# A change to a kernel

A Trainium2 kernel in Tile. Each change is traced through the code before it is run; then its result is given, and at the end why.

## The inputs

The reference program's inputs, by name, type and shape:

~~~text
x: float32 [1, 128, 256]
ctx_768: float32 [1, 12544, 192]
L0_xattn_Wq: float32 [256, 256]
L0_xattn_bq: float32 [256]
L0_xattn_Wk: float32 [192, 256]
L0_xattn_bk: float32 [256]
L0_xattn_Wv: float32 [192, 256]
L0_xattn_bv: float32 [256]
L0_xattn_W1: float32 [256, 512]
L0_xattn_b1: float32 [512]
L0_xattn_W2: float32 [512, 256]
L0_xattn_b2: float32 [256]
L0_attn_c_attn_w: float32 [256, 768]
L0_attn_c_attn_b: float32 [768]
L0_attn_c_proj_w: float32 [256, 256]
L0_attn_c_proj_b: float32 [256]
L0_ffn_Wg: float32 [256, 8]
L0_ffn_bg: float32 [8]
L0_ffn_W1: float32 [8, 256, 1024]
L0_ffn_b1: float32 [8, 1024]
L0_ffn_W2: float32 [8, 1024, 256]
L0_ffn_b2: float32 [8, 256]
L1_xattn_Wq: float32 [256, 1024]
L1_xattn_Wk: float32 [192, 1024]
L1_xattn_Wv: float32 [192, 1024]
L1_xattn_Wo: float32 [1024, 256]
L1_xattn_bo: float32 [256]
L1_attn_W: float32 [256, 256]
L1_ffn_router_kernel_DE: float32 [256, 8]
L1_ffn_kernel_gating_EDF: float32 [8, 256, 512]
L1_ffn_kernel_up_EDF: float32 [8, 256, 512]
L1_ffn_kernel_down_EFD: float32 [8, 512, 256]
~~~

## The kernel

This version passes the check below. Parts that the changes do not touch are left out, as marked.

~~~python
from contextlib import ExitStack, contextmanager
import concourse.bass as bass
import concourse.tile as tile
from concourse import mybir
from concourse.masks import make_identity
from concourse._compat import with_exitstack
F32 = mybir.dt.float32
AF = mybir.ActivationFunctionType
ALU = mybir.AluOpType
AX = mybir.AxisListType
P = 128
D = 256
C = 192
SK = 12544
NH = 16
NE = 8
KB = 512
SB = 1024
RING = 27
EPS = 1e-5
ROW_BV, ROW_XB2, ROW_AV, ROW_PROJ, ROW_BO, ROW_BG = 0, 256, 512, 768, 1024, 1280
ROWS = 1288
COL_BQ, COL_BK, COL_XB1, COL_AQK, COL_B1 = 0, 2, 4, 8, 12
COLS = 76
@with_exitstack
def perceiver(ctx: ExitStack, tc: tile.TileContext, a: dict, out: bass.AP):
    nc = tc.nc
    const = ctx.enter_context(tc.tile_pool(name="const", bufs=1))
    ring = ctx.enter_context(tc.tile_pool(name="ring", bufs=RING))
    xp = ctx.enter_context(tc.tile_pool(name="xp", bufs=2))
    small = ctx.enter_context(tc.tile_pool(name="small", bufs=4))
    banks = {}
    @contextmanager
    def psum_pool(name, w):
        with tc.tile_pool(name=name, bufs=2, space=bass.MemoryType.PSUM) as pool:
            banks["pool"], banks["w"] = pool, w
            yield pool
    def ps_s(name):
        return banks["pool"].tile([P, 2, KB], F32, tag="s", name=name)
    def ps_w(name):
        return banks["pool"].tile([P, KB], F32, tag="w", name=name, bufs=banks["w"])
    def slot(name):
        return ring.tile([P, 2 * KB], F32, tag="p", name=name)
    def slot_weight(name, ap):
        k, n = ap.shape
        t = slot(name)[:, : (k // P) * n].rearrange("p (c n) -> p c n", n=n)
        nc.sync.dma_start(t, ap.rearrange("(c p) n -> p c n", p=P))
        return t
    ps_wide, ps_t, ps_mm = ps_s, ps_w, ps_w
    x = xp.tile([P, D], F32, tag="x", name="x0")
    nc.sync.dma_start(x, a["x"][0])
    def weight(pool, name, ap, tag=None):
        k, n = ap.shape
        t = pool.tile([P, k // P, n], F32, tag=tag or name, name=name)
        nc.sync.dma_start(t, ap.rearrange("(c p) n -> p c n", p=P))
        return t
    def context_weight(pool, name, ap):
        n = ap.shape[1]
        lo = pool.tile([P, n], F32, tag=name + "_lo", name=name + "_lo")
        hi = pool.tile([P, n], F32, tag=name + "_hi", name=name + "_hi")
        nc.sync.dma_start(lo, ap[0:P, :])
        nc.sync.dma_start(hi[0:64, :], ap[P:C, :])
        nc.sync.dma_start(hi[64:P, :], ap[P:C, :])
        return lo, hi
    ident = const.tile([P, P], F32, name="ident")
    make_identity(nc, ident)
    ones = const.tile([P, P], F32, name="ones")
    nc.gpsimd.memset(ones, 1.0)
    headmask = const.tile([P, 8], F32, name="headmask")
# ... lines 70 to 78 left out
    parity = const.tile([P, 2], F32, name="parity")
# ... lines 80 to 83 left out
    causal = const.tile([P, P], F32, name="causal")
# ... lines 85 to 89 left out
    rank = const.tile([P, NE], F32, name="rank")
    for e in range(NE):
        nc.gpsimd.memset(rank[:, e : e + 1], float(NE - e))
    eps = const.tile([P, 1], F32, name="eps")
    nc.gpsimd.memset(eps, EPS)
    rows = const.tile([1, ROWS], F32, name="rows")
    cols = const.tile([P, COLS], F32, name="cols")
    nc.sync.dma_start(cols, a["cols"])
    nc.sync.dma_start(rows, a["rows"])
    def add_row(ps, off, n, start=False, rows=rows):
        nc.tensor.matmul(ps, ones[0:1, :], rows[0:1, off : off + n], start=start, stop=True)
    def layernorm(x, name):
        stats = small.tile([P, nc.vector.BN_STATS_DIM], F32, tag="bnst", name=name + "_st")
        nc.vector.bn_stats(stats, x)
        mv = small.tile([P, nc.vector.BN_AGGR_DIM], F32, tag="bnmv", name=name + "_mv")
        nc.vector.bn_aggr(mv, stats)
        std = small.tile([P, 1], F32, tag="std", name=name + "_std")
        nc.scalar.activation(std, mv[:, 1:2], AF.Sqrt, bias=eps)
        rstd = small.tile([P, 1], F32, tag="rstd", name=name + "_rstd")
        nc.vector.reciprocal(rstd, std)
        xn = xp.tile([P, D], F32, tag="xn", name=name)
        nc.vector.tensor_scalar(xn, x, mv[:, 0:1], rstd, ALU.subtract, ALU.mult)
        return xn, transposed(xp, xn, 2, name + "T", tag="xnT")
    def transposed(pool, t, n, name, tag):
        tT = pool.tile([P, n, P], F32, tag=tag, name=name)
        for g in range(0, n, 4):
            m = min(4, n - g)
            pt = ps_t(f"{name}_ps{g}")
            for i in range(m):
                nc.tensor.transpose(pt[:, i * P : (i + 1) * P], t[:, (g + i) * P : (g + i + 1) * P], ident)
            nc.vector.tensor_copy(tT[:, g : g + m, :].rearrange("p c n -> p (c n)"), pt[:, : m * P])
        return tT
    def residual(x, ps, name):
        y = xp.tile([P, D], F32, tag="x", name=name)
        nc.vector.tensor_tensor(y, ps, x, ALU.add)
        return y
    def block_diagonal(pool, qT, chunk, qbd):
        nc.vector.tensor_tensor(
            qbd[:, 8 * chunk : 8 * chunk + 8, :],
            qT.unsqueeze(1).to_broadcast([P, 8, P]),
            headmask.unsqueeze(2).to_broadcast([P, 8, P]),
            ALU.mult,
        )
    def normalised(pool, acc, hd, name):
        rden = small.tile([P, NH], F32, tag="rden", name=name + "_rden")
        nc.vector.reciprocal(rden, acc[:, :, hd])
        o = pool.tile([P, NH, hd], F32, tag="o", name=name)
        nc.vector.tensor_tensor(
            o, acc[:, :, 0:hd], rden.unsqueeze(2).to_broadcast([P, NH, hd]), ALU.mult
        )
        return o.rearrange("p h d -> p (h d)")
    NS = (SK + SB - 1) // SB
    def load_context(pool, name, s, bufs):
        k0 = s * SB
        n = min(SB, SK - k0)
        h = n // 2
        lo = pool.tile([P, SB], F32, tag="ctx_lo", name=name + "_lo", bufs=bufs)
        hi = pool.tile([P, SB // 2], F32, tag="ctx_hi", name=name + "_hi", bufs=bufs)
        nc.sync.dma_start(lo[:, :n], a["ctxT"][0:P, k0 : k0 + n])
        for r in range(2):
            nc.sync.dma_start(
                hi[64 * r : 64 * r + 64, :h], a["ctxT"][P:C, k0 + r * h : k0 + (r + 1) * h]
            )
        return lo, hi, h
    def project_keys(name, wk, cx, j):
        lo, hi, h = cx
        ps = [ps_w(f"{name}_{r}") for r in range(2)]
        js = slice(j * P, (j + 1) * P)
        def tiled():
            for r in range(2):
                rs = slice(64 * r, 64 * r + 64)
                nc.tensor.matmul(ps[r][:, :h], wk[1][rs, js], hi[rs, :h], start=True, stop=False)
        def whole(r):
            nc.tensor.matmul(ps[r][:, :h], wk[0][:, js], lo[:, r * h : (r + 1) * h], start=False, stop=True)
        return ps, tiled, whole
    def project_values(name, wv, cx, j):
        lo, hi, h = cx
        ps = [ps_w(f"{name}_{r}") for r in range(2)]
        js = slice(j * P, (j + 1) * P)
        def tiled():
            for kc in range(h // P):
                ks = slice(kc * P, (kc + 1) * P)
                for r in range(2):
                    rs = slice(64 * r, 64 * r + 64)
                    nc.tensor.matmul(
                        ps[r][:, ks], hi[rs, ks], wv[1][rs, js], start=(kc == 0), stop=False,
                        skip_group_check=True,
                    )
        def whole(r):
            for kc in range(h // P):
                nc.tensor.matmul(
                    ps[r][:, kc * P : (kc + 1) * P], lo[:, r * h + kc * P : r * h + (kc + 1) * P],
                    wv[0][:, js], start=False, stop=True, skip_group_check=True,
                )
        return ps, tiled, whole
    def turned(name, src):
        pt = ps_w(name)
        m = src.shape[1]
        for i in range(m):
            nc.tensor.transpose(pt[:, i * P : (i + 1) * P], src[:, i, :], ident)
        return pt[:, : m * P].rearrange("p (m q) -> p m q", q=P)
    def rowed(name, src, n):
        pt = ps_w(name)
        nc.tensor.transpose(pt[0:n, 0:P], src, ident)
        r = small.tile([n, P], F32, tag="rowed", name=name + "_r", bufs=2)
        nc.vector.tensor_copy(r, pt[0:n, 0:P])
        return r
    def spread_row(dst, rows_of, e):
        n = rows_of.shape[0]
        nc.tensor.matmul(dst, ident[0:n, e : e + 1].to_broadcast([n, P]), rows_of, start=True, stop=True)
    def evacuated(i, dst, src):
        if i:
            nc.scalar.copy(dst, src)
        else:
            nc.vector.tensor_copy(dst, src)
    def router(logits, name):
        nmax = small.tile([P, 1], F32, tag="r_nmax", name=name + "_nmax")
        nc.vector.tensor_reduce(nmax, logits, AX.X, ALU.max, negate=True)
        pr = small.tile([P, NE], F32, tag="r_e", name=name + "_e")
        nc.scalar.activation(pr, logits, AF.Exp, bias=nmax)
        tot = small.tile([P, 1], F32, tag="r_tot", name=name + "_tot")
        nc.vector.tensor_reduce(tot, pr, AX.X, ALU.add)
        rtot = small.tile([P, 1], F32, tag="r_rtot", name=name + "_rtot")
        nc.vector.reciprocal(rtot, tot)
        prob = small.tile([P, NE], F32, tag="r_p", name=name + "_p")
        nc.vector.tensor_scalar(prob, pr, rtot, None, ALU.mult)
        best = []
        for i in range(2):
            m = small.tile([P, 1], F32, tag=f"r_m{i}", name=f"{name}_m{i}")
            nc.vector.tensor_reduce(m, prob, AX.X, ALU.max)
            at = small.tile([P, NE], F32, tag=f"r_at{i}", name=f"{name}_at{i}")
            nc.vector.scalar_tensor_tensor(at, prob, m, rank, ALU.is_equal, ALU.mult)
            first = small.tile([P, 1], F32, tag=f"r_first{i}", name=f"{name}_first{i}")
            nc.vector.tensor_reduce(first, at, AX.X, ALU.max)
            oh = small.tile([P, NE], F32, tag=f"r_oh{i}", name=f"{name}_oh{i}")
            nc.vector.tensor_scalar(oh, at, first, None, ALU.is_equal)
            best.append((m, oh))
            if i == 0:
                rest = small.tile([P, NE], F32, tag="r_rest", name=name + "_rest")
# ... lines 229 to 231 left out
    def combined(best, ws, scale, name):
        w = small.tile([P, NE], F32, tag="r_w", name=name + "_w")
        nc.vector.tensor_scalar(w, best[0][1], ws[0], None, ALU.mult)
        w2 = small.tile([P, NE], F32, tag="r_w2", name=name + "_w2")
        nc.vector.scalar_tensor_tensor(w2, best[1][1], ws[1], w, ALU.mult, ALU.add)
        w3 = small.tile([P, NE], F32, tag="r_w3", name=name + "_w3")
        nc.vector.tensor_scalar(w3, w2, scale, None, ALU.mult)
        return w3
    with tc.tile_pool(name="l0w", bufs=1) as lw:
# ... lines 241 to 243 left out
        with psum_pool("ps0", 2) as pp, tc.tile_pool(name="l0x", bufs=1) as work:
            AHEAD, LAG = 4, 13
            NV = 5
            sbs = [(j, s) for j in range(2) for s in range(NS)]
            groups = [(m, g) for m, (j, s) in enumerate(sbs) for g in range(min(SB, SK - s * SB) // 256)]
            per_octet = len(groups) // 2
            first = [t % per_octet % 10 == 0 for t in range(len(groups))]
            last = [t + 1 == len(groups) or first[t + 1] for t in range(len(groups))]
            range_of, start_of = [], []
            for t in range(len(groups)):
                if first[t]:
                    start_of.append(t)
                range_of.append(len(start_of) - 1)
            kTs, ps, mx, folded, rows_of, spreads, kept, os, deferred = {}, {}, {}, {}, {}, {}, {}, {}, {}
            vs = [work.tile([P, 8, 152], F32, name=f"x0_v{i}") for i in range(NV)]
            for v in vs:
                nc.gpsimd.memset(v, 1.0)
            NR = len(start_of)
            accs = work.tile([P, NR, 8, 17], F32, name="x0_accs")
            negmax = work.tile([P, NR, 8], F32, name="x0_negmax")
            ctxs = {}
            _, xnT = layernorm(x, "ln0")
            pb = ps_mm("bvb_ps")
            add_row(pb[:, :D], ROW_BV, D, start=True)
            bvb = work.tile([P, D], F32, name="bvb")
            nc.vector.tensor_copy(bvb, pb[:, :D])
            qz = work.tile([P, 2, 2, P], F32, name="x0_qz")
            for j in range(2):
# ... lines 272 to 276 left out
                qT = work.tile([P, P], F32, tag="qT", name=f"x0_qT{j}", bufs=2)
# ... lines 278 to 280 left out
                for u in range(2):
                    nc.vector.tensor_scalar(qz[:, j, u, :], qT, parity[:, u : u + 1], None, ALU.mult)
            def pieces(t):
                if t >= len(groups):
                    return []
                m, g = groups[t]
                j, s = sbs[m]
                if g == 0:
                    ctxs[m] = load_context(work, f"x0_ctx{m}", s, 2)
                    kTs[m] = work.tile([P, SB], F32, tag="kT", name=f"x0_kT{m}", bufs=3)
                lo, hi, h = ctxs[m]
                v = vs[m % NV]
                bias = cols[:, COL_BK + j : COL_BK + j + 1]
                work_of = {"k": ([], [], []), "v": ([], [], [])}
                def keys_out(r, src):
                    nc.vector.tensor_scalar(kTs[m][:, r * h : (r + 1) * h], src[:, :h], bias, None, ALU.add)
                def values_out(r, src):
                    n = h // P
                    nc.vector.tensor_copy(
                        v[:, r * n : (r + 1) * n, 0:136].rearrange("p k (h d) -> p k h d", d=17)[:, :, :, 0:16],
                        src[:, :h].rearrange("p (k h d) -> p k h d", h=8, d=16),
                    )
                def first_half(kind, make, w, evacuate):
                    unit = make(f"x0_{kind}{m}", w, ctxs[m], j)
                    tiled, whole, out = work_of[kind]
                    tiled.append(unit[1])
                    whole.append(lambda: unit[2](0))
                    out.append(lambda: evacuate(0, unit[0][0]))
                    deferred[m, kind] = lambda: unit[2](1), lambda: evacuate(1, unit[0][1])
                def second_half(kind):
                    for part, f in zip(work_of[kind][1:], deferred.pop((m, kind))):
                        part.append(f)
                short = s == NS - 1
                if g == 0:
                    first_half("k", project_keys, xwk, keys_out)
                if g == 1 or short:
                    second_half("k")
                if g == 2 or short:
                    first_half("v", project_values, xwv, values_out)
                if g == 3 or short:
                    second_half("v")
                return [f for kind in "kv" for part in work_of[kind] for f in part]
            def scores(t):
                m, g = groups[t]
                st = [ps_s(f"x0_s{t}_{k}") for k in range(2)]
                for c in range(2):
                    ks = slice((2 * g + c) * P, (2 * g + c + 1) * P)
                    for i in range(4):
                        rs = slice(32 * i, 32 * i + 32)
                        nc.tensor.matmul(
                            st[i // 2][:, i % 2, 256 * c : 256 * c + 256], kTs[m][rs, ks],
                            qz[rs, sbs[m][0]].rearrange("p u q -> p (u q)"), start=True, stop=True,
                        )
                return st
            def keep(t, st, e):
                b = range_of[t]
                ps[t] = [slot(f"x0_p{t}_{k}") for k in range(2)]
                if t == start_of[b] + 1:
                    mx[b] = work.tile([P, 2, 2, KB], F32, tag="mx", name=f"x0_mx{b}")
                late = e is not None and e - start_of[range_of[e]] < 3
                for k in range(2):
                    nc.scalar.copy(ps[t][k], st[k].rearrange("p a n -> p (a n)"))
                    if e is not None and not late:
                        exponent(e, k)
                    if first[t]:
                        continue
                    m = mx[b][:, 1 - k]
                    old = ps[t - 1][1 - k].rearrange("p (a n) -> p a n", a=2) if t == start_of[b] + 1 else m
                    nc.vector.tensor_tensor(m, st[1 - k], old, ALU.max)
                if late:
                    for k in range(2):
                        exponent(e, k)
            def fold(b):
                folded[b] = work.tile([P, 2, 2, 256], F32, tag="folded", name=f"x0_folded{b}")
                for k in (1, 0):
                    nc.vector.tensor_reduce(
                        folded[b][:, k], mx[b][:, k].rearrange("p a (c n) -> p a n c", c=2), AX.X, ALU.max
                    )
            def range_maximum(b):
                for k in (1, 0):
                    pt = turned(f"x0_mt{b}_{k}", folded[b][:, k].rearrange("p a (u q) -> p (a u) q", q=P))
                    nc.vector.tensor_reduce(
                        negmax[:, b].rearrange("p (u i) -> p i u", u=2)[:, 2 * k : 2 * k + 2],
                        pt.rearrange("p (a u) q -> p a u q", u=2), AX.X, ALU.max, negate=True,
                    )
            def range_rows(b):
                rows_of[b] = rowed(f"x0_nt{b}", negmax[:, b], 8)
            def range_spread(b):
                kept[b] = pp.tile([P, 2, 256], F32, tag="m", name=f"x0_m{b}", bufs=1)
                pbs = [ps_w(f"x0_mb{b}").rearrange("p (a n) -> p a n", a=2), kept[b]]
                for k in range(2):
                    for i in range(2):
                        for u in range(2):
                            spread_row(pbs[k][:, i, u * P : (u + 1) * P], rows_of[b], 4 * u + 2 * k + i)
                return pbs
            def range_spread_out(b, pbs):
                spreads[b] = work.tile([P, 2, 2, 256], F32, tag="spread", name=f"x0_spread{b}")
                for k in range(2):
                    n = 2 - k
                    nc.scalar.copy(spreads[b][:, k, :n], pbs[k][:, :n])
            def shares(t):
                return (2, 1) if t + LAG - 1 < len(groups) else (2, 0)
            def shift(engine, t, k, banks, by):
                if banks.stop > banks.start:
                    v = ps[t][k].rearrange("p (a c n) -> p a c n", a=2, c=2)[:, banks]
                    n = banks.stop - banks.start
                    engine.tensor_tensor(v, v, by[:, banks].unsqueeze(2).to_broadcast([P, n, 2, 256]), ALU.add)
            def shifted_gpsimd(t):
                for k in range(2):
                    shift(nc.gpsimd, t, k, slice(0, shares(t)[k]), spreads[range_of[t]][:, k])
            def shifted_vector(t):
                shift(nc.vector, t, 1, slice(shares(t)[1], 2), kept[range_of[t]])
            def exponent(t, k):
                nc.scalar.activation(ps[t][k], ps[t][k], AF.Exp)
            def attend(t):
                m, g = groups[t]
                b = range_of[t]
                if first[t]:
                    os[b] = pp.tile([P, KB], F32, tag="o", name=f"x0_o{b}", bufs=1)
                p = ps.pop(t)
                v = vs[m % NV]
                for c in range(2):
                    for u in range(2):
                        for i in range(4):
                            n0 = KB * (i % 2) + 256 * c + P * u
                            nc.tensor.matmul(
                                os[b][32 * i : 32 * i + 32, u * P : (u + 1) * P],
                                v[:, 2 * g + c, 17 * (2 * i + u) : 17 * (2 * i + u) + 32],
                                p[i // 2][:, n0 : n0 + P],
                                start=(first[t] and c == 0 and u == 0), stop=(last[t] and c == 1),
                                skip_group_check=True,
                            )
            def collected(b):
                oT = work.tile([P, 2, P], F32, tag="oT", name=f"x0_oT{b}", bufs=1)
                nc.vector.tensor_copy(oT.rearrange("p u q -> p (u q)"), os.pop(b)[:, 0:256])
                return oT
            def gather(b, oT):
                pt = turned(f"x0_ot{b}", oT)
                nc.vector.tensor_copy(
                    accs[:, b].rearrange("p (u i) d -> p u i d", u=2),
                    pt.rearrange("p u (i d) -> p u i d", i=4)[:, :, :, 0:17],
                )
            with tc.manual_schedule():
                for t in range(AHEAD):
                    for f in pieces(t):
                        f()
                oTs = {}
                for t in range(len(groups) + LAG + 1):
                    live = t < len(groups)
                    e = t - LAG + 1
                    if not 0 <= e < len(groups):
                        e = None
                    st = scores(t) if live else None
                    ended = t >= 1 and t - 1 < len(groups) and last[t - 1]
                    if 2 <= t < len(groups) + 2 and last[t - 2]:
                        range_rows(range_of[t - 2])
                    if LAG <= t < len(groups) + LAG:
                        attend(t - LAG)
                    if e is not None:
                        shifted_gpsimd(e)
                        if first[e]:
                            shifted_vector(e)
                    if live:
                        keep(t, st, e)
                    elif e is not None:
                        for k in range(2):
                            exponent(e, k)
                    if ended:
                        fold(range_of[t - 1])
                    spread = None
                    if t - LAG + 2 in start_of:
                        b = range_of[t - LAG + 2]
                        spread = range_spread(b)
                        range_spread_out(b, spread)
                    if LAG <= t < len(groups) + LAG and last[t - LAG]:
                        oTs[range_of[t - LAG]] = collected(range_of[t - LAG])
                    for f in pieces(t + AHEAD):
                        f()
                    if t - LAG + 2 < len(groups) and t - LAG + 2 >= 0 and not first[t - LAG + 2]:
                        shifted_vector(t - LAG + 2)
                    if t > LAG and last[t - LAG - 1]:
                        b = range_of[t - LAG - 1]
                        gather(b, oTs.pop(b))
                    if ended:
                        range_maximum(range_of[t - 1])
                nr = NR // 2
                acc = work.tile([P, 2, 8, 17], F32, name="x0_acc")
                allneg = small.tile([P, 2, 8], F32, tag="allneg", name="x0_allneg")
                by_octet = negmax.rearrange("p (j b) h -> p j b h", j=2)
                nc.vector.tensor_reduce(allneg, by_octet.rearrange("p j b h -> p j h b"), AX.X, ALU.min)
                fall = work.tile([P, 2, nr, 8], F32, name="x0_fall")
                nc.vector.tensor_tensor(
                    fall, allneg.unsqueeze(2).to_broadcast([P, 2, nr, 8]), by_octet, ALU.subtract
                )
                nc.scalar.activation(fall, fall, AF.Exp)
                nc.vector.tensor_tensor(
                    accs, accs, fall.rearrange("p j b h -> p (j b) h").unsqueeze(3).to_broadcast([P, NR, 8, 17]),
                    ALU.mult,
                )
                for j in range(2):
                    nc.vector.tensor_reduce(
                        acc[:, j].rearrange("p h d -> p (h d)"),
                        accs[:, j * nr : (j + 1) * nr].rearrange("p b h d -> p (h d) b"), AX.X, ALU.add,
                    )
            xw1 = slot_weight("xw1", a["L0_xattn_W1"])
# ... lines 486 to 489 left out
            for j in range(2):
                rden = small.tile([P, 8], F32, tag="rden", name=f"x0_rden{j}")
                nc.vector.reciprocal(rden, acc[:, j, :, 16])
                nc.vector.tensor_tensor(
                    om[:, j * P : (j + 1) * P].rearrange("p (i u d) -> p u i d", u=2, d=16),
                    acc[:, j].rearrange("p (u i) d -> p u i d", u=2)[:, :, :, 0:16],
                    rden.rearrange("p (u i) -> p u i", u=2).unsqueeze(3).to_broadcast([P, 2, 4, 16]), ALU.mult,
                )
            o = slot("x0_o")[:, :D]
# ... lines 499 to 519 left out
        with tc.tile_pool(name="l0a", bufs=1) as work:
            _, xnT = layernorm(x, "ln1")
            qbd = work.tile([P, NH, P], F32, tag="qbd", name="a0_qbd")
            kT = work.tile([P, 2, P], F32, name="a0_kT")
            for j in range(4):
# ... lines 525 to 530 left out
                if j < 2:
                    qT = work.tile([P, P], F32, tag="qT", name=f"a0_qT{j}", bufs=2)
# ... lines 533 to 540 left out
            v = work.tile([P, NH, 17], F32, name="a0_v")
            nc.gpsimd.memset(v[:, :, 16:17], 1.0)
            nc.vector.tensor_copy(v[:, :, 0:16], pv[:, :D].rearrange("p (h d) -> p h d", d=16))
            acc = work.tile([P, NH, 17], F32, name="a0_acc")
            for g in range(2):
# ... lines 546 to 548 left out
                sm = work.tile([P, 8, P], F32, tag="sm", name=f"a0_sm{g}", bufs=2)
                nc.vector.tensor_tensor(sm, st, causal.unsqueeze(1).to_broadcast([P, 8, P]), ALU.add)
                nmax = small.tile([P, 8], F32, tag="a_nmax", name=f"a0_nmax{g}")
                nc.vector.tensor_reduce(nmax, sm, AX.X, ALU.max, negate=True)
                sh = work.tile([P, 8, P], F32, tag="sh", name=f"a0_sh{g}", bufs=2)
                nc.vector.tensor_tensor(sh, sm, nmax.unsqueeze(2).to_broadcast([P, 8, P]), ALU.add)
                p = work.tile([P, 8, P], F32, tag="ap", name=f"a0_p{g}", bufs=2)
# ... lines 556 to 572 left out
    lw = ctx.enter_context(tc.tile_pool(name="l1w", bufs=1))
# ... lines 574 to 576 left out
    with tc.tile_pool(name="l0f", bufs=2) as work:
# ... lines 578 to 580 left out
        _, xnT = layernorm(x, "ln2")
# ... lines 582 to 586 left out
        den = small.tile([P, 1], F32, tag="den", name="f0_den")
        nc.vector.tensor_scalar(den, best[0][0], best[1][0], 1e-6, ALU.add, ALU.add)
        rden = small.tile([P, 1], F32, tag="rden1", name="f0_rden")
        nc.vector.reciprocal(rden, den)
        we = combined(best, (best[0][0], best[1][0]), rden, "f0")
        for e in range(NE):
            w1 = [slot_weight(f"f0_w1_{e}_{c}", a["L0_ffn_W1"][e, c * P : (c + 1) * P]) for c in range(2)]
            w2 = [slot_weight(f"f0_w2_{e}_{c}", a["L0_ffn_W2"][e, c * 512 : (c + 1) * 512]) for c in range(2)]
            st = ps_wide(f"f0_h{e}").rearrange("p a (b n) -> p (a b) n", n=P)
            for f in range(8):
                for c in range(2):
                    nc.tensor.matmul(
                        st[:, f, :], w1[c][:, 0, f * P : (f + 1) * P], xnT[:, c, :], start=(c == 0), stop=(c == 1)
                    )
            hb = work.tile([P, 8, P], F32, tag="hb", name=f"f0_hb{e}")
            b1 = cols[:, COL_B1 + 8 * e : COL_B1 + 8 * e + 8]
            nc.vector.tensor_tensor(hb, st, b1.unsqueeze(2).to_broadcast([P, 8, P]), ALU.add)
            hT = work.tile([P, 8, P], F32, tag="hT", name=f"f0_hT{e}")
            nc.scalar.activation(hT, hb, AF.Gelu_apprx_tanh)
# ... lines 606 to 609 left out
            y = xp.tile([P, D], F32, tag="x", name=f"x3_{e}")
            nc.vector.scalar_tensor_tensor(y, py[:, :D], we[:, e : e + 1], x, ALU.mult, ALU.add)
            x = y
    with tc.tile_pool(name="l1x", bufs=1) as work:
        ywk = context_weight(work, "ywk", a["L1_xattn_Wk"])
        ywv = context_weight(work, "ywv", a["L1_xattn_Wv"])
        PASSES, LAG = NH // 2, NS + 1
        periods = [(j, s) for j in range(PASSES) for s in range(NS)]
        NP = len(periods)
        ctxs, kTs, vs, ps, mx, sums, spreads, os = {}, {}, {}, {}, {}, {}, {}, {}
        folded, negm, rows_of = {}, {}, {}
        _, xnT = layernorm(x, "ln3")
        ywq = [slot_weight(f"ywq{c}", a["L1_xattn_Wq"][c * P : (c + 1) * P]) for c in range(2)]
        qT = work.tile([P, 8, P], F32, name="x1_qT")
        for g in range(2):
# ... lines 625 to 632 left out
            nc.vector.tensor_scalar(
                qT[:, 4 * g : 4 * g + 4, :].rearrange("p j n -> p (j n)"), pq, 0.125, None, ALU.mult
            )
        oT = work.tile([P, 8, P], F32, name="x1_oT")
        def tiles_of(s):
            n = min(SB, SK - s * SB) // P
            return [(0, 4), (4, 4)] if n == 8 else [(0, n)]
        def context(t):
            ctxs[t] = load_context(work, f"x1_ctx{t}", (t + 1) % NS, 2)
        def keys(t):
            j, s = periods[t]
            kTs[t] = work.tile([P, SB], F32, tag="kT", name=f"x1_kT{t}", bufs=2)
            cx = ctxs[t - 1]
            h = cx[2]
            pk, tiled, whole = project_keys(f"x1_k{t}", ywk, cx, j)
            def out(r):
                dst = kTs[t][:, r * h : (r + 1) * h]
                if r:
                    nc.scalar.copy(dst, pk[r][:, :h])
                else:
                    nc.vector.tensor_copy(dst, pk[r][:, :h])
            return tiled, whole, out
        def values(t):
            j, s = periods[t]
            vs[t] = work.tile([P, 8, P], F32, tag="v", name=f"x1_v{t}", bufs=3)
            cx = ctxs[t + LAG - 2]
            n = cx[2] // P
            pv, tiled, whole = project_values(f"x1_v{t}", ywv, cx, j)
            def out(r):
                nc.scalar.copy(
                    vs[t][:, r * n : (r + 1) * n, :].rearrange("p k d -> p (k d)"), pv[r][:, : n * P]
                )
            return tiled, whole, out
        def scores(t):
            j, s = periods[t]
            sts = []
            for i, (c0, n) in enumerate(tiles_of(s)):
                st = ps_s(f"x1_s{t}_{i}")
                for c in range(n):
                    ks = slice((c0 + c) * P, (c0 + c + 1) * P)
                    for u in range(2):
                        rs = slice(64 * u, 64 * u + 64)
                        nc.tensor.matmul(
                            st[:, u, c * P : (c + 1) * P], kTs[t][rs, ks], qT[rs, j, :], start=True, stop=True
                        )
                sts.append(st[:, :, : n * P])
            return sts
        def scores_kept(p, n):
            return p.rearrange("p (a n) -> p a n", a=2)[:, :, : n * P]
        def keep(t, sts, between=None):
            j, s = periods[t]
            ps[t] = [slot(f"x1_p{t}_{i}") for i in range(len(sts))]
            if s == 0:
                mx[j] = work.tile([P, 2, KB], F32, tag="mx", name=f"x1_mx{j}")
            def copy(i):
                nc.scalar.copy(scores_kept(ps[t][i], sts[i].shape[2] // P), sts[i])
            def maximum(i):
                n = sts[i].shape[2] // P
                if s == 0 and i == 0:
                    return
                old = scores_kept(ps[t][0], 4) if s == 0 else mx[j][:, :, : n * P]
                nc.vector.tensor_tensor(mx[j][:, :, : n * P], sts[i], old, ALU.max)
            copy(0)
            if between is not None:
                between()
            if len(sts) == 2:
                maximum(1)
                copy(1)
            maximum(0)
        def fold(j):
            folded[j] = work.tile([P, 2, P], F32, tag="folded", name=f"x1_folded{j}")
            nc.vector.tensor_reduce(folded[j], mx[j].rearrange("p a (c q) -> p a q c", q=P), AX.X, ALU.max)
        def pass_maximum(j):
            pt = turned(f"x1_mt{j}", folded[j])
            negm[j] = small.tile([P, 2], F32, tag="negm", name=f"x1_negm{j}")
            nc.vector.tensor_reduce(negm[j], pt, AX.X, ALU.max, negate=True)
        def pass_rows(j):
            rows_of[j] = rowed(f"x1_nt{j}", negm[j], 2)
        def pass_spread(j):
            spreads[j] = work.tile([P, 2, P], F32, tag="spread", name=f"x1_spread{j}", bufs=2)
            pb = ps_w(f"x1_mb{j}")
            for u in range(2):
                spread_row(pb[:, u * P : (u + 1) * P], rows_of[j], u)
            nc.scalar.copy(spreads[j].rearrange("p u q -> p (u q)"), pb[:, : 2 * P])
        def shifted(t):
            j, s = periods[t]
            for p, (c0, n) in zip(ps[t], tiles_of(s)):
                v = p.rearrange("p (a c q) -> p a c q", a=2, q=P)[:, :, :n, :]
                engine = nc.gpsimd if j < PASSES - 1 else nc.vector
                engine.tensor_tensor(
                    v, v, spreads[j].unsqueeze(2).to_broadcast([P, 2, n, P]), ALU.add
                )
        def exponents(t):
            j, s = periods[t]
            for p, (c0, n) in zip(ps[t], tiles_of(s)):
                v = scores_kept(p, n)
                nc.scalar.activation(v, v, AF.Exp)
        def attend(t):
            j, s = periods[t]
            o = ps_w(f"x1_o{t}")
            total = sum(n for c0, n in tiles_of(s))
            for p, (c0, n) in zip(ps[t], tiles_of(s)):
                for c in range(n):
                    for u in range(2):
                        us = slice(64 * u, 64 * u + 64)
                        n0 = KB * u + c * P
                        nc.tensor.matmul(
                            o[us, 0:P], vs[t][:, c0 + c, us], p[:, n0 : n0 + P], start=(c0 + c == 0),
                            stop=(c0 + c == total - 1), skip_group_check=True,
                        )
            return o
        def added(t, i):
            j, s = periods[t]
            tiles = tiles_of(s)
            if i >= len(tiles):
                return
            p, n = ps[t][i], tiles[i][1]
            if j == PASSES - 1:
                if s == 0 and i == 0:
                    sums[j] = work.tile([P, 2, KB], F32, tag="wide", name=f"x1_sums{t}")
# ... lines 753 to 758 left out
            part = work.tile([P, 2, P], F32, tag="part", name=f"x1_part{t}_{i}", bufs=3)
# ... lines 760 to 763 left out
            total = work.tile([P, 2, P], F32, tag="sums", name=f"x1_sums{t}_{i}", bufs=2)
            nc.gpsimd.tensor_tensor(total, sums[j], part, ALU.add)
            sums[j] = total
        def attended(t, o):
            j, s = periods[t]
            if s == 0:
                os[j] = work.tile([P, P], F32, tag="o", name=f"x1_oacc{j}", bufs=2)
                nc.vector.tensor_copy(os[j], o[:, 0:P])
            else:
                nc.vector.tensor_tensor(os[j], o[:, 0:P], os[j], ALU.add)
        def pass_end(j):
            pd = ps_w(f"x1_den{j}")
            n = sums[j].shape[2] // P
            for c in range(n):
                for u in range(2):
                    nc.tensor.matmul(
                        pd[64 * u : 64 * u + 64, 0:P], ones[:, 0:64], sums[j][:, u, c * P : (c + 1) * P],
                        start=(c == 0), stop=(c == n - 1), skip_group_check=True,
                    )
            nc.vector.reciprocal(pd[:, 0:P], pd[:, 0:P])
            nc.vector.tensor_tensor(oT[:, j, :], os[j], pd[:, 0:P], ALU.mult)
        with tc.manual_schedule():
# ... lines 786 to 792 left out
            for t in range(NP + LAG):
# ... lines 794 to 827 left out
                def evicted():
                    k[2](1)
                    for r in range(2):
                        v[2](r)
                if short:
                    for f in (k, v):
                        for r in range(2):
                            f[1](r)
                if live:
                    keep(t, sts, evicted if short else None)
                if end:
                    fold(periods[t][0])
                if late:
                    exponents(e)
                if short:
                    k[2](0)
                elif k and v:
                    for r in range(2):
                        k[1](r)
                    for r in range(2):
                        k[2](r)
                if end:
                    pass_maximum(periods[t][0])
                if o is not None:
                    if end:
                        added(before, 1)
                    del ps[before]
                if v and not short:
                    for r in range(2):
                        v[1](r)
                    for r in range(2):
                        v[2](r)
                if end:
                    pass_rows(periods[t][0])
                if 0 < before and periods[before - 1][1] == NS - 1:
                    pass_end(periods[before - 1][0])
            pass_end(PASSES - 1)
        ywo = [slot_weight(f"ywo{i}", a["L1_xattn_Wo"][512 * i : 512 * i + 512]) for i in range(2)]
        py = ps_mm("x1_py")
        for j in range(8):
            nc.tensor.matmul(py[:, :D], oT[:, j, :], ywo[j // 4][:, j % 4, :], start=(j == 0), stop=False)
        add_row(py[:, :D], ROW_BO, D)
        x = residual(x, py[:, :D], "x4")
    with tc.tile_pool(name="l1a", bufs=1) as work:
# ... lines 872 to 875 left out
        wsum = work.tile([P, D], F32, name="a1_wsum")
        nc.scalar.copy(wsum, pc[:, :D])
        ps = ps_mm("a1_ps")
        for c in range(2):
            nc.tensor.matmul(ps[:, :P], xnT[:, c, :], xnT[:, c, :], start=(c == 0), stop=(c == 1))
        nmax = small.tile([P, 1], F32, tag="s_nmax", name="a1_nmax")
        nc.vector.tensor_reduce(nmax, ps[:, :P], AX.X, ALU.max, negate=True)
        nb = small.tile([P, 1], F32, tag="s_nb", name="a1_nb")
        nc.vector.tensor_scalar(nb, nmax, 1.0 / 16.0, None, ALU.mult)
        ex = work.tile([P, P], F32, name="a1_e")
        nc.scalar.activation(ex, ps[:, :P], AF.Exp, bias=nb, scale=1.0 / 16.0)
        tot = small.tile([P, 1], F32, tag="s_tot", name="a1_tot")
        nc.vector.tensor_reduce(tot, ex, AX.X, ALU.add)
        rtot = small.tile([P, 1], F32, tag="s_rtot", name="a1_rtot")
        nc.vector.reciprocal(rtot, tot)
        pr = work.tile([P, P], F32, name="a1_p")
        nc.vector.tensor_scalar(pr, ex, rtot, None, ALU.mult)
        vac = work.tile([P, P], F32, name="a1_vac")
        nc.vector.scalar_tensor_tensor(vac, pr, 0.01, pr, ALU.is_lt, ALU.mult)
        vs = small.tile([P, 1], F32, tag="s_vs", name="a1_vs")
        nc.vector.tensor_reduce(vs, vac, AX.X, ALU.add)
        sp = work.tile([P, P], F32, name="a1_sp")
        nc.vector.tensor_tensor(sp, pr, vac, ALU.subtract)
        ss = small.tile([P, 1], F32, tag="s_ss", name="a1_ss")
        nc.vector.tensor_reduce(ss, sp, AX.X, ALU.add)
        ss1 = small.tile([P, 1], F32, tag="s_ss1", name="a1_ss1")
        nc.vector.tensor_scalar(ss1, ss, 1e-9, None, ALU.add)
        rs = small.tile([P, 1], F32, tag="s_rs", name="a1_rs")
        nc.vector.reciprocal(rs, ss1)
        spn = work.tile([P, P], F32, name="a1_spn")
# ... lines 906 to 910 left out
        vs1 = small.tile([P, 1], F32, tag="s_vs1", name="a1_vs1")
        nc.vector.tensor_scalar(vs1, vs, 0.01, None, ALU.mult)
        y = xp.tile([P, D], F32, tag="x", name="x5")
        nc.vector.scalar_tensor_tensor(y, wsum, vs1, x, ALU.mult, ALU.add)
        x = y
    with tc.tile_pool(name="l1f", bufs=2) as work:
        _, xnT = layernorm(x, "ln5")
# ... lines 918 to 921 left out
        dif = small.tile([P, 1], F32, tag="dif", name="f1_dif")
        nc.vector.tensor_tensor(dif, best[1][0], best[0][0], ALU.subtract)
        e2 = small.tile([P, 1], F32, tag="e2", name="f1_e2")
        nc.scalar.activation(e2, dif, AF.Exp)
        den = small.tile([P, 1], F32, tag="den", name="f1_den")
        nc.vector.tensor_scalar(den, e2, 1.0, None, ALU.add)
        rden = small.tile([P, 1], F32, tag="rden1", name="f1_rden")
        nc.vector.reciprocal(rden, den)
        we = combined(best, (1.0, e2), rden, "f1")
        for e in range(NE):
# ... lines 932 to 941 left out
            act = work.tile([P, 512], F32, tag="act", name=f"f1_act{e}")
            nc.scalar.activation(act, st[:, 0, :], AF.Silu)
            fuse = work.tile([P, 4, P], F32, tag="fuse", name=f"f1_fuse{e}")
# ... lines 945 to 948 left out
            y = xp.tile([P, D], F32, tag="x", name=f"x6_{e}")
# ... lines 950 to 952 left out
_AS_GIVEN = [
# ... lines 954 to 958 left out
def kernel(**inputs):
# ... lines 960 to 983 left out
    for name, v in lay.items():
        v = np.ascontiguousarray(v)
        arrays[f"in_{name}_dram"] = v
        aps[name] = nc.dram_tensor(
            f"in_{name}_dram", v.shape, mybir.dt.from_np(v.dtype), kind="ExternalInput"
        ).ap()
    out = nc.dram_tensor("out_0_dram", (1, P, D), F32, kind="ExternalOutput").ap()
# ... lines 991 to 995 left out
~~~

## The check

Each version is built for the chip and then run in the instruction-level simulator with its race detector on. The run must end, and the outputs must be finite and agree with the reference within bounds. A version can fail by a data race, a semaphore race, a deadlock, NaN or inf, wrong values, a read of memory that it has not written, or a refusal by the build. The simulator fills memory that was never written with NaN and refuses most reads of bytes that still belong to an earlier tile. Tile gives a tile its slot at its first write; tiles of one tag take their slots in the order in which the code first writes them, while other ready work may be reordered; a deadlock over slots is found when the kernel is built. The race detector takes semaphore waits and drains, with what follows from them, as order. Queue order serves between TensorE's matmuls and transposes, except in the row-tile case below; on another engine it does not order a compute instruction's write after an earlier compute instruction's read, whatever the distance. It also counts as data races, when nothing orders them, two engines on one PSUM bank and 32-partition quadrant, reads included; two matmuls from different row tiles of one tiling mode into one bank and quadrant; and two Pool instructions in which different Q7 cores both read or both write the same 16 partitions, the cores being counted from each operand's start partition. A wait on an engine's compute instruction covers its earlier compute instructions. Most reads of SBUF or PSUM bytes last written under another tensor's name are refused, padding included.

## Change 1, to the kernel above

~~~diff
--- before.py
+++ after.py
@@ -182,21 +182,13 @@
                     wv[0][:, js], start=False, stop=True, skip_group_check=True,
                 )
         return ps, tiled, whole
-    def turned(name, src):
-        pt = ps_w(name)
+    def turned(pt, src):
         m = src.shape[1]
         for i in range(m):
             nc.tensor.transpose(pt[:, i * P : (i + 1) * P], src[:, i, :], ident)
         return pt[:, : m * P].rearrange("p (m q) -> p m q", q=P)
-    def rowed(name, src, n):
-        pt = ps_w(name)
-        nc.tensor.transpose(pt[0:n, 0:P], src, ident)
-        r = small.tile([n, P], F32, tag="rowed", name=name + "_r", bufs=2)
-        nc.vector.tensor_copy(r, pt[0:n, 0:P])
-        return r
-    def spread_row(dst, rows_of, e):
-        n = rows_of.shape[0]
-        nc.tensor.matmul(dst, ident[0:n, e : e + 1].to_broadcast([n, P]), rows_of, start=True, stop=True)
+    def spread_column(dst, col):
+        nc.tensor.transpose(dst, col.to_broadcast([P, P]), ident)
     def evacuated(i, dst, src):
         if i:
             nc.scalar.copy(dst, src)
@@ -254,7 +246,7 @@
                 if first[t]:
                     start_of.append(t)
                 range_of.append(len(start_of) - 1)
-            kTs, ps, mx, folded, rows_of, spreads, kept, os, deferred = {}, {}, {}, {}, {}, {}, {}, {}, {}
+            kTs, ps, mx, folded, spreads, kept, os, deferred = {}, {}, {}, {}, {}, {}, {}, {}
             vs = [work.tile([P, 8, 152], F32, name=f"x0_v{i}") for i in range(NV)]
             for v in vs:
                 nc.gpsimd.memset(v, 1.0)
@@ -332,46 +324,41 @@
                             qz[rs, sbs[m][0]].rearrange("p u q -> p (u q)"), start=True, stop=True,
                         )
                 return st
-            def keep(t, st, e):
+            def keep(t, st):
                 b = range_of[t]
                 ps[t] = [slot(f"x0_p{t}_{k}") for k in range(2)]
                 if t == start_of[b] + 1:
                     mx[b] = work.tile([P, 2, 2, KB], F32, tag="mx", name=f"x0_mx{b}")
-                late = e is not None and e - start_of[range_of[e]] < 3
                 for k in range(2):
                     nc.scalar.copy(ps[t][k], st[k].rearrange("p a n -> p (a n)"))
-                    if e is not None and not late:
-                        exponent(e, k)
                     if first[t]:
                         continue
                     m = mx[b][:, 1 - k]
                     old = ps[t - 1][1 - k].rearrange("p (a n) -> p a n", a=2) if t == start_of[b] + 1 else m
                     nc.vector.tensor_tensor(m, st[1 - k], old, ALU.max)
-                if late:
-                    for k in range(2):
-                        exponent(e, k)
             def fold(b):
                 folded[b] = work.tile([P, 2, 2, 256], F32, tag="folded", name=f"x0_folded{b}")
                 for k in (1, 0):
-                    nc.vector.tensor_reduce(
-                        folded[b][:, k], mx[b][:, k].rearrange("p a (c n) -> p a n c", c=2), AX.X, ALU.max
-                    )
+                    m = mx[b][:, k].rearrange("p a (c n) -> p a c n", c=2)
+                    nc.vector.tensor_tensor(folded[b][:, k], m[:, :, 0], m[:, :, 1], ALU.max)
+            def bank_m(name):
+                return pp.tile([P, KB], F32, tag="m", name=name, bufs=1)
             def range_maximum(b):
                 for k in (1, 0):
-                    pt = turned(f"x0_mt{b}_{k}", folded[b][:, k].rearrange("p a (u q) -> p (a u) q", q=P))
+                    pt = bank_m(f"x0_mt{b}_1") if k else ps_w(f"x0_mt{b}_0")
+                    pt = turned(pt, folded[b][:, k].rearrange("p a (u q) -> p (a u) q", q=P))
                     nc.vector.tensor_reduce(
                         negmax[:, b].rearrange("p (u i) -> p i u", u=2)[:, 2 * k : 2 * k + 2],
                         pt.rearrange("p (a u) q -> p a u q", u=2), AX.X, ALU.max, negate=True,
                     )
-            def range_rows(b):
-                rows_of[b] = rowed(f"x0_nt{b}", negmax[:, b], 8)
             def range_spread(b):
-                kept[b] = pp.tile([P, 2, 256], F32, tag="m", name=f"x0_m{b}", bufs=1)
-                pbs = [ps_w(f"x0_mb{b}").rearrange("p (a n) -> p a n", a=2), kept[b]]
+                pbs = [x.rearrange("p (a n) -> p a n", a=2) for x in (ps_w(f"x0_mb{b}"), bank_m(f"x0_m{b}"))]
+                kept[b] = pbs[1]
                 for k in range(2):
                     for i in range(2):
                         for u in range(2):
-                            spread_row(pbs[k][:, i, u * P : (u + 1) * P], rows_of[b], 4 * u + 2 * k + i)
+                            h = 4 * u + 2 * k + i
+                            spread_column(pbs[k][:, i, u * P : (u + 1) * P], negmax[:, b, h : h + 1])
                 return pbs
             def range_spread_out(b, pbs):
                 spreads[b] = work.tile([P, 2, 2, 256], F32, tag="spread", name=f"x0_spread{b}")
@@ -415,7 +402,7 @@
                 nc.vector.tensor_copy(oT.rearrange("p u q -> p (u q)"), os.pop(b)[:, 0:256])
                 return oT
             def gather(b, oT):
-                pt = turned(f"x0_ot{b}", oT)
+                pt = turned(ps_w(f"x0_ot{b}"), oT)
                 nc.vector.tensor_copy(
                     accs[:, b].rearrange("p (u i) d -> p u i d", u=2),
                     pt.rearrange("p u (i d) -> p u i d", i=4)[:, :, :, 0:17],
@@ -426,43 +413,37 @@
                         f()
                 oTs = {}
                 for t in range(len(groups) + LAG + 1):
-                    live = t < len(groups)
-                    e = t - LAG + 1
-                    if not 0 <= e < len(groups):
-                        e = None
-                    st = scores(t) if live else None
-                    ended = t >= 1 and t - 1 < len(groups) and last[t - 1]
-                    if 2 <= t < len(groups) + 2 and last[t - 2]:
-                        range_rows(range_of[t - 2])
-                    if LAG <= t < len(groups) + LAG:
-                        attend(t - LAG)
+                    e, o = t - LAG + 1, t - LAG
+                    e = e if 0 <= e < len(groups) else None
+                    o = o if 0 <= o < len(groups) else None
+                    st = scores(t) if t < len(groups) else None
+                    b = range_of[t - 2] if 2 <= t < len(groups) + 2 and last[t - 2] else None
+                    spread = range_spread(b) if b is not None else None
+                    if o is not None:
+                        attend(o)
                     if e is not None:
                         shifted_gpsimd(e)
                         if first[e]:
                             shifted_vector(e)
-                    if live:
-                        keep(t, st, e)
-                    elif e is not None:
+                    if t < len(groups):
+                        keep(t, st)
+                    if b is not None:
+                        range_spread_out(b, spread)
+                    if e is not None:
                         for k in range(2):
                             exponent(e, k)
-                    if ended:
+                    if 0 <= t - LAG + 2 < len(groups) and not first[t - LAG + 2]:
+                        shifted_vector(t - LAG + 2)
+                    if 1 <= t < len(groups) + 1 and last[t - 1]:
                         fold(range_of[t - 1])
-                    spread = None
-                    if t - LAG + 2 in start_of:
-                        b = range_of[t - LAG + 2]
-                        spread = range_spread(b)
-                        range_spread_out(b, spread)
-                    if LAG <= t < len(groups) + LAG and last[t - LAG]:
-                        oTs[range_of[t - LAG]] = collected(range_of[t - LAG])
+                        range_maximum(range_of[t - 1])
+                    if o is not None and last[o]:
+                        oTs[range_of[o]] = collected(range_of[o])
                     for f in pieces(t + AHEAD):
                         f()
-                    if t - LAG + 2 < len(groups) and t - LAG + 2 >= 0 and not first[t - LAG + 2]:
-                        shifted_vector(t - LAG + 2)
                     if t > LAG and last[t - LAG - 1]:
                         b = range_of[t - LAG - 1]
                         gather(b, oTs.pop(b))
-                    if ended:
-                        range_maximum(range_of[t - 1])
                 nr = NR // 2
                 acc = work.tile([P, 2, 8, 17], F32, name="x0_acc")
                 allneg = small.tile([P, 2, 8], F32, tag="allneg", name="x0_allneg")
@@ -617,7 +598,7 @@
         periods = [(j, s) for j in range(PASSES) for s in range(NS)]
         NP = len(periods)
         ctxs, kTs, vs, ps, mx, sums, spreads, os = {}, {}, {}, {}, {}, {}, {}, {}
-        folded, negm, rows_of = {}, {}, {}
+        folded, negm = {}, {}
         _, xnT = layernorm(x, "ln3")
         ywq = [slot_weight(f"ywq{c}", a["L1_xattn_Wq"][c * P : (c + 1) * P]) for c in range(2)]
         qT = work.tile([P, 8, P], F32, name="x1_qT")
@@ -703,16 +684,14 @@
             folded[j] = work.tile([P, 2, P], F32, tag="folded", name=f"x1_folded{j}")
             nc.vector.tensor_reduce(folded[j], mx[j].rearrange("p a (c q) -> p a q c", q=P), AX.X, ALU.max)
         def pass_maximum(j):
-            pt = turned(f"x1_mt{j}", folded[j])
+            pt = turned(ps_w(f"x1_mt{j}"), folded[j])
             negm[j] = small.tile([P, 2], F32, tag="negm", name=f"x1_negm{j}")
             nc.vector.tensor_reduce(negm[j], pt, AX.X, ALU.max, negate=True)
-        def pass_rows(j):
-            rows_of[j] = rowed(f"x1_nt{j}", negm[j], 2)
         def pass_spread(j):
             spreads[j] = work.tile([P, 2, P], F32, tag="spread", name=f"x1_spread{j}", bufs=2)
             pb = ps_w(f"x1_mb{j}")
             for u in range(2):
-                spread_row(pb[:, u * P : (u + 1) * P], rows_of[j], u)
+                spread_column(pb[:, u * P : (u + 1) * P], negm[j][:, u : u + 1])
             nc.scalar.copy(spreads[j].rearrange("p u q -> p (u q)"), pb[:, : 2 * P])
         def shifted(t):
             j, s = periods[t]
@@ -857,8 +836,6 @@
                         v[1](r)
                     for r in range(2):
                         v[2](r)
-                if end:
-                    pass_rows(periods[t][0])
                 if 0 < before and periods[before - 1][1] == NS - 1:
                     pass_end(periods[before - 1][0])
             pass_end(PASSES - 1)
~~~

### Trace

1. The hunks in order.
- `turned` takes a PSUM tile. `rowed` and `spread_row` go, and `spread_column` transposes a broadcast column.
- `rows_of` leaves the dict line.
- `keep` loses `e` and its exponents.
- `fold` becomes a `tensor_tensor` max of two halves. `bank_m` gives a `[P, KB]` tile of tag "m", `bufs=1`, used by `range_maximum` (k = 1) and `range_spread`.
- `gather` passes `ps_w`.
- The main loop is reordered: spread at `last[t - 2]`, fold and maximum at `last[t - 1]` after `shifted_vector`.
- The last layer's `pass_*` functions use `negm[j]` directly, and `pass_rows` goes.

2. `spread_column`: `nc.tensor.transpose(dst, col.to_broadcast([P, P]), ident)`. Is the value the same? The Trainium skill's TensorE page gives a transpose as `out = in.T @ identity`, so out[i, q] = col[q]. The old path gave row e of the transposed negmax, which is negmax[q, e]. Both put negmax[q, h] in every partition, with h = `4 * u + 2 * k + i` as before. The destination is 128 fp32 columns inside one bank, input and output both fp32. Nothing wrong in the values.

3. `fold`: `m` is `[P, 2, 2, 256]` as (p, a, c, n), and `m[:, :, 0]` and `m[:, :, 1]` are `[P, 2, 256]`, the shape of `folded[b][:, k]`. Both inputs are in SBUF and start at partition 0. The old reduce over c took the same maximum. Closed by the shapes.

4. PSUM space: tag "s" is 2 slots of 2 banks (4), "w" is 2, "o" is 1, "m" is 1, so 8 in all. `bank_m` is 128 x 512 fp32, 2 KiB per partition, as the old `[P, 2, 256]` was. No growth. In `range_spread`, `x` in the comprehension is local and does not disturb the layer's `x`.

5. Tag "m" has one slot and now two tiles per range: `x0_mt{b}_1`, then `x0_m{b}`. Is the previous `kept` finished before the slot is taken again? For a range of ten starting at S, last is S+9.
- t = S+10: `range_maximum(b)` writes mt{b}_1.
- t = S+11: `range_spread(b)` writes m{b}.
- `shifted_vector(t - LAG + 2)` handles group t-11, so group S+9 is shifted at t = S+20.
- Range b+1, if it also has ten groups, ends at S+19, and its `range_maximum` is at t = S+20, placed after the `shifted_vector` line.

For two ranges of ten the order just holds, with no trip to spare.

6. Are all ranges ten long? SK = 12544 and SB = 1024 give NS = 13, the last super-block having 256 columns. Groups per octet are 12 x 4 + 1 = 49. `first[t]` is `t % per_octet % 10 == 0`, so starts are 0, 10, 20, 30, 40, 49, 59, 69, 79, 89. Range 4 is groups 40 to 48: nine groups. Range 9 is 89 to 97, also nine.

7. By hand around range 4. m3 is written at t = 41, because `last[39]` holds.
- t = 49: `shifted_vector(38)` reads `kept[3]`. Then `last[48]` holds, so `fold(4)` and `range_maximum(4)` run, and the transposes write `bank_m("x0_mt4_1")`, a new tile in m3's only slot. The DVE `tensor_reduce` reads it.
- t = 50: `range_spread(4)` writes x0_m4 in the same slot. Only later in that trip does `shifted_vector(39)` come, since 50-13+2 = 39.

Does group 39 read m3? `range_of[39]` is 3. `shares(39)` tests 39+12 = 51 < 98 and gives (2, 1), so `slice(1, 2)` is not empty and `kept[3][:, 1:2]` is read. So m3 has a reader one trip after its slot's next owner is first written.

8. What does that mean for the slot? A tile is released once all its accessors are done, so mt4_1's first transpose needs `shifted_vector(39)` done. In the written DVE order, `range_maximum(4)`'s reduce precedes `shifted_vector(39)`, and that reduce waits for the transposes of mt4_1. The cycle is: transpose waits for release of m3, release waits for shift 39, shift 39 stands behind the reduce, the reduce waits for the transpose. The loop sits under `tc.manual_schedule()`, whose name says that the written order is kept, so nothing moves shift 39 ahead.

9. Same question for tag "spread" (pool `work`, `bufs=1`). `range_spread_out(4)` writes `x0_spread4` at t = 50, while `shifted_gpsimd(e)` with e = t-12 reads `spreads[3]` for group 39 at t = 51. Spread4 needs its slot one trip before spread3's last reader. For a ten-group range the last read is at t = S+21 and the next write is in the same trip after it, so only the nine-group ranges break. The old condition `t - LAG + 2 in start_of` gave t = 51 for range 4, after `shifted_gpsimd(39)`. The old code tied the spread to the start of a range; the new one ties it to the end, which comes one trip early for a short range. Step 7's finding is thus repeated on a second tag.

10. Remaining places. `keep(t, st)` then the exponents: group e was shifted on Pool earlier in the trip and on DVE either there (first) or in the trip before, so each exponent still follows its shifts. The "w" tiles: `x0_mb{b}` is written at the top of the trip and read out by ACT before `pieces` asks for more. Transposes into "m" and "w" share no bank with the accumulating "o" tile.

11. Last layer: `negm[j]` is written by `pass_maximum`, and `spread_column` reads it in `pass_spread`. The caller of `pass_spread` is in lines left out.

12. Weighing: values, shapes and banks hold. The slot order at the nine-group range does not: at t = 49 the only "m" slot is demanded while group 39's shift, written in trip 50, must still read it, and "spread" does the same at trips 50 and 51. With written order kept this is met while the kernel is built, before any simulation. The remaining doubt is whether the builder may issue those two shifts earlier, since their inputs are ready. The forecast is a deadlock over slots.

Verdict before the run: it deadlocks (chance of passing: 10 in 100).

### Result

The version deadlocked.

~~~text
DeadlockException: Deadlock detected!
Tile x0_ctx16_lo_2746 (needed by I-2748, InstDMACopy from kernel.py::148) is waiting for a slot of tag 'ctx_lo' of pool 'l0x' (bufs=2); all of that tag's slots are held by x0_ctx14_lo_2361, x0_ctx15_lo_2560.
Tile x0_mt4_1_2349 (needed by I-2350, InstMatmult from kernel.py::188) is waiting for a slot of tag 'm' of pool 'ps0' (bufs=1); all of that tag's slots are held by x0_m3_1927.
If the tiles on a line above must be live at the same time, raise bufs= for their tag or give some of them another tag.
  line 968, in kernel: with tile.TileContext(nc) as tc:
~~~

## Trying a fix

Steps 7 to 9 found this: `x0_mt4_1` waits for the one "m" slot held by `x0_m3`, whose reader for group 39 comes later. The `ctx_lo` line follows the stall. Maximum and spread must go by range start; `fold` must stay, since "mx" is rewritten at trip 50.

~~~diff
--- before.py
+++ after.py
@@ -418,5 +418,5 @@
                     o = o if 0 <= o < len(groups) else None
                     st = scores(t) if t < len(groups) else None
-                    b = range_of[t - 2] if 2 <= t < len(groups) + 2 and last[t - 2] else None
+                    b = range_of[t - LAG + 2] if t - LAG + 2 in start_of else None
                     spread = range_spread(b) if b is not None else None
                     if o is not None:
@@ -437,5 +437,6 @@
                     if 1 <= t < len(groups) + 1 and last[t - 1]:
                         fold(range_of[t - 1])
-                        range_maximum(range_of[t - 1])
+                    if t - LAG + 3 in start_of:
+                        range_maximum(range_of[t - LAG + 3])
                     if o is not None and last[o]:
                         oTs[range_of[o]] = collected(range_of[o])
~~~

For range 4, the maximum moves to trip 50, after `shifted_vector(39)`, and the spread to trip 51, after `shifted_gpsimd(39)`; range 9 moves likewise to trips 99 and 100. Group 40 first needs its spread at trip 52. Ten-group ranges keep their trips, and no space is added. A deferred projection half can hold one "w" slot, leaving one for each new tile. The main doubt is a later fault, perhaps in the last layer, that the deadlock hid. Chance of passing: 84 in 100.

The patched version passed the check.

The run confirms that moving the maximum and the spread of ranges 4 and 9 one trip later ends the deadlock; on a chip it was not run. It cures the fault, range 9 included. "Steps 7 to 9" takes in too much: step 9 shows a wait, with no circle. "must go by range start" is one remedy; the spread moves because it reads `negmax`. In trip 51 only `range_spread_out(4)` stands after `shifted_gpsimd(39)`; `range_spread(4)` stands before it. Range 4's and 9's earlier trip is given up.

## Why change 1 failed

The rule: a slot is taken at first write, as the check says, and its holder's accessors must be done first. It deadlocks here because the read that would free the slot stands on VectorE behind a read of the new tile.

Before the change, both `x0_mt` tiles came from `ps_w`, and for range 4 "m" was written only at t = 51, after shift 39.

On a chip. The build stops while the instructions are being ordered, so no program exists and nothing reaches a chip.

On a chip. The build stops while the instructions are being ordered, so no program exists and nothing reaches a chip.

The trace in hindsight. Steps 7 and 8 decided it.

Step 9 is false in "only the nine-group ranges break", and step 12 in ""spread" does the same". `x0_spread4` on ScalarE merely waits for Pool's shift 39 at t = 51, and the printed lines make that shift wait on nothing behind `x0_spread4`. The patched version moves that spread too, so its run does not test this order.

Step 8 took the kept order from the name `tc.manual_schedule()`, and step 12 left open whether shift 39 could be issued earlier; the deadlock shows that it was not. Step 11 rested on the left-out caller of `pass_spread`; the patched version leaves those lines alone and passes, which settles it for the check.

To carry over. When another tile joins a tag, take the shortest range and ask whether the last use of the tile that holds the slot waits, by queue order or by data, on the first write of the new tile. Here a reader of the new tile stood before that last use on one queue. A late slot alone is only a wait; it deadlocks when that circle closes.
